# A change to a kernel

A Trainium2 kernel in raw Bass. Each change is traced through the code before it is run; then its result is given, and at the end why.

## The inputs

The reference program's inputs, by name, type and shape:

~~~text
x: float32 [32, 64, 1024]
itok_B_0_15: int32 [32]
L0_cond_weights: float32 [16, 64, 64]
L0_ffn_w_gate: float32 [8, 341, 128]
L0_ffn_w_up: float32 [8, 341, 128]
L0_ffn_w_down: float32 [8, 128, 341]
~~~

## The kernel

This version passes the check below. Parts that the changes do not touch are left out, as marked.

~~~python
import itertools
from contextlib import ExitStack
import concourse.bass as bass
from concourse import mybir
ALU = mybir.AluOpType
ACT = mybir.ActivationFunctionType
F32 = mybir.dt.float32
F16 = mybir.dt.float16
BF16 = mybir.dt.bfloat16
I32 = mybir.dt.int32
AX = mybir.AxisListType
P = 128
TOK = 256
# ... lines 14 to 17 left out
G2 = (-1, 1)
T2 = (-1, 1)
def octonion_signs():
    s = {(0, 0): 1}
    for i in range(1, 8):
        s[0, i] = 1
        s[i, 0] = 1
        s[i, i] = -1
    for a, b, c in TRIPLES:
        for x, y in ((a, b), (b, c), (c, a)):
            s[x, y] = 1
            s[y, x] = -1
    return [[s[i ^ k, i] for i in range(8)] for k in range(8)]
RHO = (1, 1, 1, 1, 1, 1, 1, -1)
# ... lines 32 to 37 left out
def plan():
    e = octonion_signs()
    part, q, pr, r = {}, {}, {}, {}
    for K in range(4):
# ... lines 42 to 65 left out
    for K in range(4):
        for h in range(2):
            total = {}
            def add(w, f, i):
                for j, s in w:
                    total[j, i] = total.get((j, i), 0) + s * f
# ... lines 72 to 83 left out
            assert {x: v for x, v in total.items() if v} == {(i ^ k, i): e[k][i] for i in range(8)}
    return q, pr, r
def down_plan():
    e = octonion_signs()
    corr = {}
    for h in range(2):
        for v in range(2):
            for K in range(4):
                for p in range(4):
                    j = K ^ p
                    given = RHO[K + 4 * h] * KAPPA[p + 4 * v] * F_SIGN[h, v][j] * sum(
                        parity(K & r) * parity(j & r) * parity(p & r) for r in range(4)) // 4
                    if given != e[K + 4 * h][p + 4 * v]:
                        assert (h, v, p) not in corr
                        corr[h, v, p] = (K, weight((j + 4 * (h ^ v), 8 * e[K + 4 * h][p + 4 * v])))
            assert sorted(corr[h, v, p][0] for p in range(4)) == [0, 1, 2, 3]
    return corr
def build(nc, x, cond, cond_w, w_gate, w_up, w_down, out, count):
    NB, C, D = x.shape
    NQ = w_gate.shape[1]
    NT = NB * C // TOK
    BPT = TOK // C
    assert D == 8 * P and 2 * C == P and w_gate.shape == w_up.shape == w_down.shape == (P, NQ, 8, P)
# ... lines 107 to 126 stand in the diff
    Y_PIECES = [slice(0, 4), slice(4, 8), slice(8, 14)]
    NY = len(Y_PIECES)
    wq, wpr, wr = plan()
    corr = down_plan()
# ... lines 131 to 133 left out
    order += [both(j, -1, -1) for j in range(1, 4)] + [both(j, -1, 1) for j in range(1, 4)]
    order += [weight((1, 1), (4, 1)), weight((6, 1), (7, 1)), weight((1, -1), (4, 1)), weight((6, 1), (7, -1))]
    order += [weight((4, 1)), weight((7, 1)), weight((4, -1))]
# ... lines 137 to 142 stand in the diff
    with ExitStack() as ctx:
        def sb(name, shape, dt):
# ... lines 145 to 151 stand in the diff
        y_f = sb("y_f", [P, NOP, TOK], F32)
        y_sq = sb("y_sq", [P, 8, TOK], BF16)
        h_op = sb("h_op", [P, NC, 2, 2, TOK], F16)
        z_op = sb("z_op", [P, NR, 2, 4, TOK], F16)
        h_f = sb("h_f", [P, NC, 2, TOK], F32)
        h_pairs = sb("h_pairs", [P, 2, 2, TOK], F32)
        z_f = sb("z_f", [P, 4, TOK], F32)
        x_in = sb("x_in", [P, SUB, D], F32)
        o_sb = sb("o_sb", [P, SUB, D], F32)
        cond_bd = sb("cond_bd", [P, SUB, P], F32)
        q_sb = sb("q_sb", [P, 2, TOK], F32)
        pu_sb = sb("pu_sb", [P, 2, 2, TOK], F32)
        p_sb, u_sb = pu_sb[:, 0], pu_sb[:, 1]
        ud_sb = sb("ud_sb", [P, SUB, 2, 2, P], F32)
        wd_sb = sb("wd_sb", [P, SUB, 2, 2, 2, P], F32)
        ident = sb("ident", [P, P], F16)
        ones = sb("ones", [P, P], F32)
        minus_ident = sb("minus_ident", [P, P], F16)
        ones_bf = sb("ones_bf", [P, P], BF16)
        idx_sb = sb("idx_sb", [1, NB], I32)
        small = sb("small", [P, 64], F32)
        ps = ctx.enter_context(nc.psum_tensor("ps", [P, 8, 512], F32))
        h_op_f32 = h_op[:].rearrange("p a b c t -> p (a b c t)").bitcast(F32)
# ... lines 175 to 189 left out
        scale = [col(7), col(8), col(9)]
# ... lines 191 to 209 left out
        def gate_scale(T):
            return of_tile(T, 7)
        def up_scale(T):
            return of_tile(T, 8)
        def down_scale(T):
            return of_tile(T, 9)
        Q_BANK, Y_BANK = 6, 7
        def bank_r(s, m):
            return ps[:, 3 * s + m, :].rearrange("p (h t) -> p h t", h=2)
# ... lines 219 to 224 stand in the diff
        bank_norm = ps[:, Y_BANK, 0:TOK]
        def totals(m):
            return ps[:, Y_BANK, TOK:TOK + 1] if m == 2 else ps[:, 3 + m, 0:NQ]
        bank_mix = ps[:, Y_BANK, :].rearrange("p (r o) -> p r o", r=4)
        def down_banks(s):
            return {"c0": ps[:, 3 * s, :].rearrange("p (k o) -> p k o", k=4),
                    "c1": ps[:, 3 * s + 1, :].rearrange("p (k o) -> p k o", k=4),
                    "u0": ps[:, 3 * s + 2, :].rearrange("p (r h o) -> p r h o", r=2, h=2),
                    "u1": ps[:, Q_BANK + s, :].rearrange("p (r h o) -> p r h o", r=2, h=2)}
        gate_loaded = [sem(f"gate_loaded_{w}") for w in range(NQ)]
        up_loaded = [sem(f"up_loaded_{w}") for w in range(NQ)]
# ... lines 236 to 247 left out
        total_ready = sem("total_ready")
        scale_ready = sem("scale_ready")
        fixed_scales = sem("fixed_scales")
# ... lines 251 to 256 stand in the diff
        y_done = sem("y_done")
        y_copied = sem("y_copied")
        y_squared = sem("y_squared")
# ... lines 260 to 265 left out
        q_copied = sem("q_copied")
        pr_done = sem("pr_done")
        gate_done = sem("gate_done")
        up_done = sem("up_done")
        p_ready = sem("p_ready")
        g_ready = sem("g_ready")
        u_ready = sem("u_ready")
        silu_ready = sem("silu_ready")
        h_ready = sem("h_ready")
# ... lines 275 to 280 stand in the diff
        z_ready_dve = sem("z_ready_dve")
        z_hi_ready = sem("z_hi_ready")
        z_lo_ready = sem("z_lo_ready")
# ... lines 284 to 288 left out
        w_added = sem("w_added")
        o_mixed = sem("o_mixed")
        o_ready = sem("o_ready")
# ... lines 292 to 300 stand in the diff
                    (slice(a, a + 1), signs[a]) for a in range(2)]
# ... lines 302 to 309 stand in the diff
            for r in range(4):
                r1, r0 = divmod(r, 2)
                terms = []
                for a in range(2):
                    first = 4 * (h ^ v) + 2 * a
                    sign = f[2 * a] * (1, parity(r1))[a]
                    other = parity(r0) if f[2 * a] == f[2 * a + 1] else -parity(r0)
                    terms += [(first, sign), (first + 1, sign * other)]
                mixes[h, v, r] = sorted(terms, key=lambda t: -t[1])
        MIXES = [(w, h, v) for w in range(NQ) for h, v in F_SIGN]
        assert len(MIXES) == len(MIX_AT)
        def back_to_outputs(eng, s, r0):
            o = o_sb[:, s, :].rearrange("p (h a b o) -> p h a b o", h=2, a=2, b=2)
            for h in range(2):
                for k0 in range(2):
                    signs = [RHO[4 * h + 2 * k1 + k0] * parity(k0 & r0) for k1 in range(2)]
                    k1_runs = [(slice(0, 2), signs[0])] if signs[0] == signs[1] else [
                        (slice(k1, k1 + 1), signs[k1]) for k1 in range(2)]
                    for k1, sign in k1_runs:
                        dst = o[:, h, k1, k0, :]
                        last = eng.tensor_tensor(dst, dst, wd_sb[:, s, k1, r0, h, :],
                                                 ALU.add if sign > 0 else ALU.subtract)
# ... lines 332 to 346 left out
        def _(sp):
# ... lines 348 to 355 left out
            def rows(T, s):
                return slice(T * TOK + s * P, T * TOK + (s + 1) * P)
            def load_residual(T, s):
                if T > 0:
                    sp.wait_ge(out_stored[s], 16 * T)
                sp.dma_start(o_sb[:, s, :], xr[rows(T, s), :]).then_inc(residual_loaded[s], 16)
            def store(T, s):
                sp.wait_ge(o_ready, SUB * T + s + 1)
                sp.dma_start(outr[rows(T, s), :], o_sb[:, s, :]).then_inc(out_stored[s], 16)
# ... lines 365 to 376 left out
            sp.wait_ge(down_c_ready, len(corr))
# ... lines 378 to 388 left out
            for h in range(2):
                cols = slice(h * D // 2, (h + 1) * D // 2)
                sp.wait_ge(c_added, SUB * NT + h)
                sp.dma_start(outr[rows(NT - 1, 1), cols], o_sb[:, 1, cols]).then_inc(out_stored[1], 16)
            for s in range(SUB):
                sp.wait_ge(out_stored[s], 16 * (NT + s))
        @block.gpsimd
        def _(pool):
# ... lines 397 to 402 left out
            for dst, value in ((ident, 1.0), (minus_ident, -1.0)):
                pool.affine_select(out=dst[:], in_=dst[:], compare_op=ALU.not_equal, fill=value, base=0,
                                   pattern=[[-1, P]], channel_multiplier=1).then_inc(ident_set, 1)
            def signed_add(dst, a, b, sign):
                return pool.tensor_tensor(dst, a, b, ALU.add if sign > 0 else ALU.subtract)
            def sum_y(T):
# ... lines 409 to 411 left out
                for lo, hi in ((0, 1), (1, 2), (2, 4)):
                    signed_add(y_f[:, 8 + lo:8 + hi], y_f[:, lo:hi], y_f[:, 4 + lo:4 + hi], TAU[lo]
                               ).then_inc(y_summed, 1)
                pool.wait_ge(y_summed, 5 * T + 3)
                for b in range(2):
                    signed_add(y_f[:, 12 + b], y_f[:, 8 + 2 * b], y_f[:, 9 + 2 * b], T2[b]
                               ).then_inc(y_summed, 1)
            assert TAU[2] == TAU[3]
# ... lines 420 to 425 stand in the diff
                pool.wait_ge(pairs_ready, n + 1)
                if k > 0:
# ... lines 428 to 435 stand in the diff
                if T > 0:
                    for s in range(SUB):
                        back(pool, T - 1, s)
                if T == 0:
                    pool.wait_ge(slots_built[1], NQ * NBUILD)
# ... lines 441 to 447 left out
                if T + 1 < NT:
                    sum_y(T + 1)
                for k in range(2, NR - 1):
                    round_of_z(T, k)
            back(pool, NT - 1, 0)
        @block.scalar
        def _(act):
            def copy_y(T, r):
# ... lines 456 to 458 left out
                act.activation(y_f[:, 2 * r:2 * r + 2, :], bank_y(T, r), ACT.Copy).then_inc(y_copied, 1)
# ... lines 460 to 462 left out
            def y_hi(T):
                act.wait_ge(scales_set, NS * T + 5)
                if T > 0:
                    act.wait_ge(pr_done, NC * T)
                    act.wait_ge(up_done, NC * T)
                for i, ops in enumerate(Y_PIECES):
                    if i == NY - 1:
                        act.wait_ge(y_summed, 5 * T + 5)
                    act.activation(y_op[:, ops, 0, :], y_f[:, ops], ACT.Copy, scale=y_up(T)
                                   ).then_inc(y_hi_ready, 1)
            def split_h(T, c):
                n, s = NC * T + c, c % 2
                act.wait_ge(h_ready, n + 1)
                if T > 0 and c == 0:
                    act.wait_ge(down_u_done, SUB * T)
# ... lines 478 to 489 stand in the diff
                else:
                    act.wait_ge(z_ready, (NR - 1) * T + k + 1)
                if T == 0 and k % 2 == 0:
                    for m in range(2):
# ... lines 494 to 500 stand in the diff
                if (c, half) in Y_AT_FIRST:
# ... lines 502 to 518 stand in the diff
                n = SUB * T + s
                act.wait_ge(down_u_done, n + 1)
                act.wait_ge(scales_set, NS * (T + 1))
                if T > 0:
                    act.wait_ge(wd_ready, n - 1)
                act.activation(ud_sb[:, s], down_banks(s)["u1"], ACT.Copy, scale=down_scale(T)).then_inc(ud_ready, 1)
            def mix_out(i):
                w, h, v = MIXES[i]
                act.wait_ge(down_mixed, i + 1)
                act.activation(down_u[:, w, v, :, h, :], bank_mix, ACT.Copy).then_inc(down_u_ready, 1)
            def sum_abs(n, src, size, dst):
                if n > 0:
                    act.wait_ge(abs_summed, n)
                act.activation(junk[:, 0:size], src, ACT.Abs, accum_out=dst).then_inc(abs_summed, 1)
            def sum_abs_of(m, w):
                act.wait_ge((gate_loaded, up_loaded)[m][w], 16)
                sum_abs(NQ * m + w, raw[m][w].rearrange("p j o -> p (j o)"), raw_n, abs_sum[m][:, w:w + 1])
            for w in range(NQ):
# ... lines 537 to 542 left out
            act.activation(warm, ones[:, 0:1], ACT.Silu)
            for w in range(NQ):
# ... lines 545 to 547 left out
            for w in range(NQ - 1):
# ... lines 549 to 551 left out
            sum_abs(2 * NQ - 1, raw_down_at, NQ * raw_n, abs_sum[2])
            corr_list = list(corr.items())
            per_chunk = -(-len(corr_list) // len(CORR_AFTER))
            for T in range(NT):
                for c in range(NC):
                    chunk(T, c)
                    if T == 0 and c in CORR_AFTER:
                        act.wait_ge(tern_ready[2], NQ)
                        i = per_chunk * CORR_AFTER.index(c)
                        for (h, v, p), (_, ((j, eight),)) in corr_list[i:i + per_chunk]:
                            act.activation(down_c[:, :, v, p, h, :], tern_down[:, :, j, :], ACT.Copy,
# ... lines 563 to 568 stand in the diff
                split_h(T, NC - 1)
                if T + 1 < NT:
                    y_hi(T + 1)
                for k in range(len(Z_LO_AFTER), NR):
# ... lines 573 to 576 left out
        def _(dve):
            def signed_add(dst, a, b, sign):
                return dve.tensor_tensor(dst, a, b, ALU.add if sign > 0 else ALU.subtract)
            def scales(m):
                dve.wait_ge(totals_ready, m + 1)
                src = totals(m)
                if m < 2:
                    dve.tensor_reduce(total[m], src, AX.X, ALU.add).then_inc(total_ready, 1)
                    dve.wait_ge(total_ready, m + 1)
                    src = total[m]
                for dst, f in ((scale[m], 1.0), (half[m], 0.5), (minus_half[m], -0.5)):
                    dve.tensor_scalar(dst, src, f / count, None, ALU.mult).then_inc(scale_ready, 1)
            def scales_of_ffn():
                dve.wait_ge(scale_ready, 6)
                dve.tensor_scalar(bound_scale, scale[0], scale[1], float(D), ALU.mult, ALU.mult).then_inc(
                    fixed_scales, 1)
                dve.tensor_scalar(up_top, scale[1], TOP_H, None, ALU.mult).then_inc(fixed_scales, 1)
            def scale_of_down():
                dve.wait_ge(scale_ready, 9)
                dve.tensor_scalar(down_top, scale[2], 0.25 / TOP_H, None, ALU.mult).then_inc(fixed_scales, 1)
            def ternary(m, w, dst, src, n):
                dve.wait_ge(scale_ready, 3 * (m + 1))
                dve.tensor_scalar(dst, src, minus_half[m], None, ALU.is_lt).then_inc(compared, 1)
                dve.wait_ge(compared, n + 1)
                dve.scalar_tensor_tensor(out=dst, in0=src, scalar=half[m], in1=dst, op0=ALU.is_gt,
# ... lines 602 to 619 stand in the diff
                scale_down(T)
            def y_scales(T):
                n = NS * T
# ... lines 623 to 628 left out
                dve.tensor_scalar(y_down(T), y_pow(T), SQRT_SHIFT / TOP_Y, 2.0 ** -64, ALU.mult, ALU.max
# ... lines 630 to 632 left out
                dve.tensor_scalar(gate_scale(T), y_down(T), scale[0], None, ALU.mult).then_inc(scales_set, 1)
            def h_scales(T):
                n = NS * T
                dve.wait_ge(fixed_scales, 2)
                dve.tensor_scalar(h_bound(T), y_norm2(T), bound_scale, 2.0 ** -100, ALU.mult, ALU.max
# ... lines 638 to 644 left out
                dve.tensor_scalar(up_scale(T), y_down(T), up_top, h_up(T), ALU.mult, ALU.mult
                                  ).then_inc(scales_set, 1)
            def scale_down(T):
                dve.wait_ge(fixed_scales, 3)
                dve.tensor_scalar(down_scale(T), h_pow(T), down_top, None, ALU.mult).then_inc(scales_set, 1)
            def y_lo(T, pieces=range(NY)):
                dve.wait_ge(scales_set, NS * T + 5)
                for i in pieces:
                    ops = Y_PIECES[i]
                    dve.wait_ge(y_hi_ready, NY * T + i + 1)
                    dve.scalar_tensor_tensor(out=y_op[:, ops, 1, :], in0=y_f[:, ops], scalar=y_up(T),
                                             in1=y_op[:, ops, 0, :], op0=ALU.mult, op1=ALU.subtract
                                             ).then_inc(y_ready, 1)
            def h_lo(T, c):
# ... lines 659 to 669 stand in the diff
                pair_up(signed_add, NR - 1, pu_sb).then_inc(pairs_ready_dve, 1)
                dve.wait_ge(pairs_ready_dve, T + 1)
                signed_add(z_dve[:, 0:2], pu_sb[:, 0], pu_sb[:, 1], 1)
                signed_add(z_dve[:, 2:4], pu_sb[:, 0], pu_sb[:, 1], -1).then_inc(z_ready_dve, 1)
            def add_p(dst, bank, m, K):
                pm = p_sb[:, m:m + 1, :]
                if GAM[K] > 0:
# ... lines 677 to 693 stand in the diff
                add_p(bank_r(s, 0), bank_r(s, 0), 0, K).then_inc(g_ready, 1)
                dve.wait_ge(up_done, n + 1)
                if n > 0:
                    dve.wait_ge(h_ready, n)
                add_p(u_sb[:], bank_r(s, 1), 1, K).then_inc(u_ready, 1)
                if c == 0:
                    dve.wait_ge(scales_set, NS * T + 9)
                dve.wait_ge(silu_ready, n + 1)
                dve.wait_ge(u_ready, n + 1)
                dve.scalar_tensor_tensor(out=bank_r(s, 0), in0=u_sb[:], scalar=up_scale(T), in1=bank_r(s, 0),
                                         op0=ALU.mult, op1=ALU.mult).then_inc(h_ready, 1)
            def add_down(T, s, halves=(0, 1)):
# ... lines 706 to 708 left out
                dve.wait_ge(down_c_done, n + 1 + (halves[0] if T == NT - 1 else 0))
                o = o_sb[:, s, :].rearrange("p (h k o) -> p h k o", h=2, k=4)
                for h in halves:
                    last = dve.scalar_tensor_tensor(out=o[:, h], in0=down_banks(s)[f"c{h}"], scalar=down_scale(T),
                                                    in1=o[:, h], op0=ALU.mult, op1=ALU.add)
                last.then_inc(c_added, 1)
            def mix_down(T, s):
# ... lines 716 to 720 left out
                for k1 in range(2):
                    last = dve.scalar_tensor_tensor(out=wd_sb[:, s, k1], in0=down_banks(s)["u0"],
                                                    scalar=down_scale(T), in1=ud_sb[:, s], op0=ALU.mult,
                                                    op1=ALU.subtract if k1 else ALU.add)
                last.then_inc(wd_ready, 1)
# ... lines 726 to 732 left out
            dve.wait_ge(up_loaded[NQ - 1], 16)
# ... lines 734 to 743 left out
            for T in range(NT):
                for c in range(NC):
# ... lines 746 to 750 left out
                    if T == 0:
# ... lines 752 to 754 left out
                            build_table(*TABLE_AFTER[c])
                        if c in DOWN_AFTER:
                            w = DOWN_AFTER[c]
# ... lines 758 to 767 stand in the diff
                for k in range(len(Z_LO_AFTER), NR):
                    z_lo(T, k)
                if T + 1 < NT:
                    y_lo(T + 1)
                if T + 1 < NT:
# ... lines 773 to 776 left out
            T = NT - 1
# ... lines 778 to 780 left out
            dve.wait_ge(residual_loaded[1], 16 * NT)
            dve.wait_ge(wd_ready, SUB * NT)
# ... lines 783 to 789 left out
        def _(pe):
            def sum_abs(m):
                pe.wait_ge(abs_summed, (NQ, 2 * NQ - 1, 2 * NQ)[m])
# ... lines 793 to 795 left out
            def mix(i):
# ... lines 797 to 803 left out
                for r in range(4):
                    for t, (j, sign) in enumerate(mixes[h, v, r]):
                        mm = pe.matmul(bank_mix[:, r, :], (ident if sign > 0 else minus_ident)[:], tern_down[:, w, j, :],
                                       start=(r == 0 and t == 0), stop=(t == 3), skip_group_check=True)
                mm.then_inc(down_mixed, 1)
            def y_round(T, r):
# ... lines 810 to 822 left out
                for i in range(2):
                    for s in range(SUB):
                        f = P * (2 * r + i)
                        mm = pe.matmul(bank_y(T, r)[:, i, P * s:P * s + P], x_in[:, s, f:f + P], cond_bd[:, s, :],
                                       start=True, stop=True)
                mm.then_inc(y_done, 1)
            def row_norms(T):
                pe.wait_ge(y_squared, 4 * T + 4)
# ... lines 831 to 840 stand in the diff
                K, q = CHUNKS[c]
                u = NU * T + c // 2
                if u > 0:
# ... lines 844 to 851 stand in the diff
                n, s = NC * T + c, c % 2
                if n >= 2:
# ... lines 854 to 865 stand in the diff
                    if n >= 2:
                        if m == 0:
                            pe.wait_ge(h_lo_ready, n - 1)
                            pe.wait_ge(h_copied, n - 1)
                        else:
                            pe.wait_ge(u_ready, n - 1)
# ... lines 872 to 879 stand in the diff
                    pe.wait_ge(y_ready, NY * T + 2)
                    own(T, c)
                    pe.wait_ge(y_ready, NY * T + 3)
# ... lines 883 to 896 left out
            def first_tile_at(c, half):
                if (c, half) in MIX_AT:
                    mix(MIX_AT.index((c, half)))
# ... lines 900 to 902 left out
                    row_norms(1)
            def down_c_of(w, halves=(0, 1)):
                for p in range(4):
# ... lines 906 to 917 stand in the diff
                begun = set() if first else set(names)
                ends = {bank: i for i, (bank, *_) in enumerate(products)}
                for i, (bank, place, operand, weights) in enumerate(products):
                    mm = pe.matmul(banks[bank][:, place], operand[:, P * s:P * s + P], weights,
                                   start=(bank not in begun), stop=(last and i == ends[bank]), skip_group_check=True)
                    begun.add(bank)
# ... lines 924 to 929 stand in the diff
                pe.wait_ge(p_ready, done - 1 + s)
            def last_down(T):
                n = NR * T
                down_banks_free(T, 0)
                pe.wait_ge(q_copied, NU * (T + 1))
                for w in range(2):
                    down_part(0, down_c_of(w), w == 0, False)
                    pe.wait_ge(z_lo_ready, n + 2 * w + 2)
# ... lines 938 to 942 left out
                pe.wait_ge(z_lo_ready, n + NR)
                down_part(0, down_u_of(2), False, True).then_inc(down_u_done, 1)
                down_part(1, down_u_of(2), False, True).then_inc(down_u_done, 1)
                for h in range(2):
                    for w in range(NQ):
                        mm = down_part(1, down_c_of(w, (h,)), w == 0, w == NQ - 1, (f"c{h}",))
                    mm.then_inc(down_c_done, 1)
            def down(T):
                n = SUB * T
                done = NC * (T + 1)
                if T == 0:
                    pe.wait_ge(down_c_ready, len(corr))
                    pe.wait_ge(down_u_ready, len(MIXES))
                for s in range(SUB):
                    down_banks_free(T, s)
                    if s == 0:
                        pe.wait_ge(q_copied, NU * (T + 1))
                    else:
                        pe.wait_ge(scales_set, NS * (T + 1) + 1)
                    for w in range(2):
                        down_part(s, down_c_of(w), w == 0, False)
                        pe.wait_ge(z_lo_ready, NR * T + 2 * w + 2)
                        down_part(s, down_u_of(w), w == 0, False)
                pe.wait_ge(h_lo_ready, done)
                for s in range(SUB):
                    down_part(s, down_c_of(2), False, True).then_inc(down_c_done, 1)
                pe.wait_ge(z_lo_ready, NR * (T + 1))
# ... lines 970 to 979 left out
            for T in range(NT):
                for c in range(NC):
# ... lines 982 to 986 left out
                    if 0 < T < NT - 1:
                        if c in Y_AFTER:
# ... lines 989 to 994 stand in the diff
                    last_down(T)
_INS = ["x", "itok_B_0_15", "L0_cond_weights", "L0_ffn_w_gate", "L0_ffn_w_up", "L0_ffn_w_down"]
def kernel(**inputs):
# ... lines 998 to 1001 left out
    def in_windows(a, axis):
        n = a.shape[axis]
# ... lines 1004 to 1010 stand in the diff
        inputs[name] = in_windows(_np.asarray(inputs[name]), 1).transpose(3, 1, 0, 2)
    inputs["L0_ffn_w_down"] = in_windows(_np.asarray(inputs["L0_ffn_w_down"]), 2).transpose(3, 2, 0, 1)
    nc = _bacc.Bacc("TRN2", target_bir_lowering=False, num_devices=1)
    arrays, args = {}, []
    for name in _INS:
        a = _np.ascontiguousarray(inputs[name])
        arrays[f"in_{name}_dram"] = a
        args.append(nc.dram_tensor(f"in_{name}_dram", a.shape, _mybir.dt.from_np(a.dtype), kind="ExternalInput").ap())
    args.append(nc.dram_tensor("out_dram", inputs["x"].shape, F32, kind="ExternalOutput").ap())
    build(nc, *args, count)
    r = _run(nc, [arrays], core_ids=[0])
    return r.results[0]["out_dram"]
~~~

## The check

Each version is built for the chip and then run in the instruction-level simulator with its race detector on. The run must end, and the outputs must be finite and agree with the reference within bounds. A version can fail by a data race, a semaphore race, a deadlock, NaN or inf, wrong values, a read of memory that it has not written, or a refusal by the build. The simulator fills memory that was never written with NaN and refuses most reads of bytes that still belong to an earlier tile.

## Change 1, to the kernel above

~~~diff
--- before.py
+++ after.py
@@ -107,20 +107,24 @@
     CHUNKS = [(K, w) for w in range(NQ) for K in range(4)]
     NC = len(CHUNKS)
     NU = NC // 2
+    MID, HALF, REST = 1, P // 2, P // 4
+    assert NQ == 3 and count // (8 * P) - 2 * P <= HALF + REST
+    ROWS = [P, HALF + REST, P]
     NR = 2 * NQ
     NOP = 14
     TOP_Y = float(2 ** 14)
     TOP_H = float(2 ** 14)
     SQRT_SHIFT = float(2 ** 64)
-    Y_AFTER = {1: 0, 2: 1, 4: 2, 5: 3}
-    NORM_AFTER = 7
+    Y_AFTER = {0: 0, 1: 1, 2: 2, 3: 3}
+    NORM_AFTER = 5
+    SCALES_AFTER = 8
     Y_AT_FIRST = {(1, 1): 0, (2, 1): 1, (3, 0): 2, (3, 1): 3}
     NORM_AT_FIRST = (4, 1)
     TERN_AFTER = {1: (1, 1), 3: (0, 2), 5: (1, 2)}
     TABLE_AFTER = {0: (0, 1), 2: (1, 1), 4: (0, 2), 6: (1, 2)}
     DOWN_AFTER = {0: 0, 6: 1, 7: 2}
     SCALES_AFTER_FIRST = 4
-    Z_LO_AFTER = {6: 0, 7: 1, 10: 2, 11: 3}
+    Z_LO_AFTER = {7: 0, 8: 1, 10: 2, 11: 3}
     Z_LO_AFTER_FIRST = {8: 0, 9: 1, 10: 2, 11: 3}
     CORR_AFTER = (8, 9, 10, 11)
     MIX_AT = [(c, half) for c in range(6, 12) for half in range(2)]
@@ -137,6 +141,11 @@
     slots = {w: n for n, w in enumerate(order)}
     assert set(slots) == {w[0] for w in [*wr.values(), *wpr.values()]} | set(wq.values())
     NSLOT = len(slots)
+    e_sign = octonion_signs()
+    KINDS = [[(1, 1), (1, -1), (-1, 1)], [(1, 1), (-1, -1), (-1, 1)]]
+    def direct_place(K, i):
+        j = K ^ i
+        return KINDS[j // 4].index((e_sign[K][i], e_sign[K + 4][i])), j
     NBUILD = 8
     xr = x.rearrange("b c t -> (b c) t")
     outr = out.rearrange("b c t -> (b c) t")
@@ -145,7 +154,9 @@
             return ctx.enter_context(nc.sbuf_tensor(name, shape, dt))
         def sem(name):
             return ctx.enter_context(nc.semaphore(name))
-        table = [sb("gate_table", [P, NSLOT, NQ, P], F16), sb("up_table", [P, NSLOT, NQ, P], F16)]
+        table = [sb("gate_table", [P, NSLOT, NQ - 1, P], F16), sb("up_table", [P, NSLOT, NQ - 1, P], F16)]
+        mid_table = sb("mid_table", [P, NSLOT, 2, HALF], F16)
+        direct = sb("direct", [P, 3, 8, 2, 2, REST], F16)
         down_u = sb("down_u", [P, NQ, 2, 4, 2, P], F16)
         down_c = sb("down_c", [P, NQ, 2, 4, 2, P], F16)
         y_op = sb("y_op", [P, NOP, 2, TOK], F16)
@@ -219,6 +230,12 @@
         def bank_pr(s):
             return ps[:, 3 * s + 2, :].rearrange("p (m t) -> p m t", m=2)
         bank_q = ps[:, Q_BANK, :].rearrange("p (m t) -> p m t", m=2)
+        def bank_mid(K):
+            return ps[:, (0, 3, 1, 4)[K], :].rearrange("p (h t) -> p h t", h=2)
+        def bank_mid_pr(K):
+            return ps[:, 3 * (K % 2) + 2, :].rearrange("p (i t) -> p i t", i=2)[:, K // 2]
+        def bank_rest(i):
+            return ps[:, 3 * i, :].rearrange("p (k t) -> p k t", k=2)
         def bank_y(T, r):
             n = [Y_BANK, 0, 1, 2][r] if T == 0 else Y_BANK
             return ps[:, n, :].rearrange("p (i t) -> p i t", i=2)
@@ -251,6 +268,7 @@
         compared = sem("compared")
         tern_ready = [sem("gate_tern_ready"), sem("up_tern_ready"), sem("down_tern_ready")]
         slots_built = [sem("gate_slots_built"), sem("up_slots_built")]
+        direct_built = sem("direct_built")
         down_mixed = sem("down_mixed")
         down_c_ready = sem("down_c_ready")
         down_u_ready = sem("down_u_ready")
@@ -275,6 +293,12 @@
         h_hi_ready = sem("h_hi_ready")
         h_copied = sem("h_copied")
         h_lo_ready = sem("h_lo_ready")
+        rest_done = sem("rest_done")
+        rest_silu_ready = sem("rest_silu_ready")
+        rest_h_ready = sem("rest_h_ready")
+        rest_hi_ready = sem("rest_hi_ready")
+        rest_copied = sem("rest_copied")
+        rest_lo_ready = sem("rest_lo_ready")
         pairs_ready = sem("pairs_ready")
         z_ready = sem("z_ready")
         pairs_ready_dve = sem("pairs_ready_dve")
@@ -292,9 +316,10 @@
         NS = 10
         z_dve = h_f[:, NC - 4:NC, 1, :]
         def z_of(k):
-            return z_dve if k == NR - 1 else z_f[:]
+            return z_dve if k == NR - 1 else z_f[0:ROWS[k // 2]]
         def pair_up(add, k, pairs):
             w, v = divmod(k, 2)
+            n_rows = ROWS[w]
             for r0 in range(2):
                 signs = [KAPPA[2 * a + 1 + 4 * v] * parity(r0) for a in range(2)]
                 a_runs = [(slice(0, 2), signs[0])] if signs[0] == signs[1] else [
@@ -302,8 +327,8 @@
                 for a, sign in a_runs:
                     c = 4 * w + 2 * a.start
                     n = a.stop - a.start
-                    op = add(pairs[:, a, r0, :], h_f[:, c:c + 2 * n - 1:2, v, :],
-                             h_f[:, c + 1:c + 2 * n:2, v, :], sign)
+                    op = add(pairs[0:n_rows, a, r0, :], h_f[0:n_rows, c:c + 2 * n - 1:2, v, :],
+                             h_f[0:n_rows, c + 1:c + 2 * n:2, v, :], sign)
             return op
         mixes = {}
         for (h, v), f in F_SIGN.items():
@@ -420,6 +445,8 @@
             def round_of_z(T, k):
                 n = (NR - 1) * T + k
                 pool.wait_ge(h_copied, NC * T + 4 * (k // 2) + 4)
+                if k // 2 == MID:
+                    pool.wait_ge(rest_copied, 2 * T + 2)
                 if n > 0:
                     pool.wait_ge(z_ready, n)
                 pair_up(signed_add, k, h_pairs).then_inc(pairs_ready, 1)
@@ -428,8 +455,9 @@
                     pool.wait_ge(z_lo_ready, NR * T + k)
                 elif T > 0:
                     pool.wait_ge(z_lo_ready, NR * T)
-                signed_add(z_f[:, 0:2], h_pairs[:, 0], h_pairs[:, 1], 1)
-                signed_add(z_f[:, 2:4], h_pairs[:, 0], h_pairs[:, 1], -1).then_inc(z_ready, 1)
+                z, pairs = z_of(k), h_pairs[0:ROWS[k // 2]]
+                signed_add(z[:, 0:2], pairs[:, 0], pairs[:, 1], 1)
+                signed_add(z[:, 2:4], pairs[:, 0], pairs[:, 1], -1).then_inc(z_ready, 1)
             pool.wait_ge(slots_built[0], NBUILD)
             sum_y(0)
             for T in range(NT):
@@ -478,12 +506,36 @@
                 if T == 0 and c % 4 == 0:
                     act.wait_ge(tern_ready[0], c // 4 + 1)
                     act.wait_ge(tern_ready[1], c // 4 + 1)
-                act.activation(h_op[:, c, :, 0, :], bank_r(s, 0), ACT.Copy).then_inc(h_hi_ready, 1)
+                mid = CHUNKS[c][1] == MID
+                rows = slice(0, HALF) if mid else slice(0, P)
+                bank = (bank_mid(CHUNKS[c][0]) if mid else bank_r(s, 0))[rows]
+                act.activation(h_op[rows, c, :, 0, :], bank, ACT.Copy).then_inc(h_hi_ready, 1)
                 if T > 0 and c % 4 == 0:
                     act.wait_ge(pairs_ready, (NR - 1) * (T - 1) + min(2 * (c // 4) + 2, NR - 1))
                     if c == NC - 4:
                         act.wait_ge(z_lo_ready, NR * T)
-                act.activation(h_f[:, c], bank_r(s, 0), ACT.Copy).then_inc(h_copied, 1)
+                act.activation(h_f[rows, c], bank, ACT.Copy).then_inc(h_copied, 1)
+            def rest_silu(T, i):
+                n = 2 * T + i
+                act.wait_ge(rest_done, n + 1)
+                if i == 0:
+                    act.wait_ge(g_ready, NC * T + 8)
+                else:
+                    act.wait_ge(h_ready, NC * T + 8)
+                act.activation(pu_sb[0:HALF, i], bank_rest(i)[HALF:P], ACT.Copy)
+                gate = bank_rest(i)[0:HALF]
+                act.activation(gate, gate, ACT.Silu, scale=gate_scale(T)[0:HALF]).then_inc(rest_silu_ready, 1)
+            def split_rest(T, i):
+                act.wait_ge(rest_h_ready, 2 * T + i + 1)
+                slots_of_i = slice(4 * MID + 2 * i, 4 * MID + 2 * i + 2)
+                for h in range(2):
+                    last = act.activation(h_op[HALF:HALF + REST, slots_of_i, h, 0, :],
+                                          bank_rest(i)[REST * h:REST * h + REST], ACT.Copy)
+                last.then_inc(rest_hi_ready, 1)
+                for h in range(2):
+                    last = act.activation(h_f[HALF:HALF + REST, slots_of_i, h, :],
+                                          bank_rest(i)[REST * h:REST * h + REST], ACT.Copy)
+                last.then_inc(rest_copied, 1)
             def z_hi(T, k):
                 if k == NR - 1:
                     act.wait_ge(z_ready_dve, T + 1)
@@ -494,7 +546,7 @@
                         act.wait_ge(slots_built[m], NBUILD * min(NQ, k + 2))
                     if k > 0:
                         act.wait_ge(tern_ready[2], NQ)
-                act.activation(z_op[:, k, 0], z_of(k), ACT.Copy).then_inc(z_hi_ready, 1)
+                act.activation(z_op[0:ROWS[k // 2], k, 0], z_of(k), ACT.Copy).then_inc(z_hi_ready, 1)
             def first_tile_at(c, half):
                 if (c, half) in MIX_AT:
                     mix_out(MIX_AT.index((c, half)))
@@ -502,17 +554,29 @@
                     copy_y(1, Y_AT_FIRST[c, half])
             def chunk(T, c):
                 n, u, s = NC * T + c, NU * T + c // 2, c % 2
+                K, w = CHUNKS[c]
                 if s == 0:
                     act.wait_ge(q_done, u + 1)
                     if n > 0:
                         act.wait_ge(p_ready, n)
-                    act.activation(q_sb[:], bank_q, ACT.Copy).then_inc(q_copied, 1)
-                if c > 0:
+                    if w == MID:
+                        act.activation(q_sb[:, K // 2], bank_q[:, K // 2], ACT.Copy).then_inc(q_copied, 1)
+                    else:
+                        act.activation(q_sb[:], bank_q, ACT.Copy).then_inc(q_copied, 1)
+                if c == 4 * (MID + 1):
+                    split_rest(T, 1)
+                elif c > 0:
                     split_h(T, c - 1)
                 if T == 0:
                     first_tile_at(c, 0)
                 act.wait_ge(g_ready, n + 1)
-                act.activation(bank_r(s, 0), bank_r(s, 0), ACT.Silu, scale=gate_scale(T)).then_inc(silu_ready, 1)
+                if w == MID:
+                    act.wait_ge(h_ready, n)
+                    act.activation(u_sb[0:HALF], bank_mid(K)[HALF:P], ACT.Copy).then_inc(u_ready, 1)
+                    gate = bank_mid(K)[0:HALF]
+                    act.activation(gate, gate, ACT.Silu, scale=gate_scale(T)[0:HALF]).then_inc(silu_ready, 1)
+                else:
+                    act.activation(bank_r(s, 0), bank_r(s, 0), ACT.Silu, scale=gate_scale(T)).then_inc(silu_ready, 1)
                 if T == 0:
                     first_tile_at(c, 1)
             def copy_down(T, s):
@@ -563,6 +627,11 @@
                                            scale=float(eight)).then_inc(down_c_ready, 1)
                     if 0 < T < NT - 1 and c in Y_AFTER:
                         copy_y(T + 1, Y_AFTER[c])
+                    if c == 4 * MID + 3:
+                        split_h(T, c)
+                        rest_silu(T, 0)
+                        split_rest(T, 0)
+                        rest_silu(T, 1)
                     z_after = Z_LO_AFTER if T > 0 else Z_LO_AFTER_FIRST
                     if c in z_after:
                         z_hi(T, z_after[c])
@@ -602,18 +671,30 @@
                                          op1=ALU.subtract).then_inc(tern_ready[m], 1)
             def build_table(m, w):
                 t, built = tern[m][w], slots_built[m]
+                rows = slice(0, HALF) if w == MID else slice(0, P)
                 def to(a, n):
-                    return table[m][:, a:a + n, w, :]
+                    return mid_table[:, a:a + n, m, :] if w == MID else table[m][:, a:a + n, w // 2, :]
                 dve.wait_ge(tern_ready[m], w + 1)
-                signed_add(to(0, 4), t[:, 0:4], t[:, 4:8], 1).then_inc(built, 1)
-                signed_add(to(4, 4), t[:, 0:4], t[:, 4:8], -1).then_inc(built, 1)
-                signed_add(to(14, 2), t[:, 4:7:2], t[:, 1:8:6], 1).then_inc(built, 1)
-                signed_add(to(16, 2), t[:, 4:7:2], t[:, 1:8:6], -1).then_inc(built, 1)
-                dve.tensor_scalar(to(18, 2), t[:, 4:8:3], 1.0, None, ALU.mult).then_inc(built, 1)
-                dve.tensor_scalar(to(20, 1), t[:, 4:5], -1.0, None, ALU.mult).then_inc(built, 1)
+                signed_add(to(0, 4), t[:, 0:4, rows], t[:, 4:8, rows], 1).then_inc(built, 1)
+                signed_add(to(4, 4), t[:, 0:4, rows], t[:, 4:8, rows], -1).then_inc(built, 1)
+                signed_add(to(14, 2), t[:, 4:7:2, rows], t[:, 1:8:6, rows], 1).then_inc(built, 1)
+                signed_add(to(16, 2), t[:, 4:7:2, rows], t[:, 1:8:6, rows], -1).then_inc(built, 1)
+                dve.tensor_scalar(to(18, 2), t[:, 4:8:3, rows], 1.0, None, ALU.mult).then_inc(built, 1)
+                dve.tensor_scalar(to(20, 1), t[:, 4:5, rows], -1.0, None, ALU.mult).then_inc(built, 1)
                 dve.wait_ge(built, NBUILD * w + 2)
                 dve.tensor_scalar(to(8, 3), to(1, 3), -1.0, None, ALU.mult).then_inc(built, 1)
                 dve.tensor_scalar(to(11, 3), to(5, 3), -1.0, None, ALU.mult).then_inc(built, 1)
+                if w == MID:
+                    for h in range(2):
+                        for high in range(2):
+                            src = t[:, 4 * (h ^ high):4 * (h ^ high) + 4, HALF:HALF + REST]
+                            signs = [kind[h] for kind in KINDS[high]]
+                            for sign in (1, -1):
+                                kinds = [k for k in range(3) if signs[k] == sign]
+                                step = kinds[-1] - kinds[0] or 1
+                                dst = direct[:, kinds[0]:kinds[-1] + 1:step, 4 * high:4 * high + 4, m, h, :]
+                                dve.tensor_scalar(dst, src.rearrange("p (a j) o -> p a j o", a=1).broadcast_to(
+                                    [P, len(kinds), 4, REST]), float(sign), None, ALU.mult).then_inc(direct_built, 1)
             def scales_of_tile(T):
                 y_scales(T)
                 h_scales(T)
@@ -659,11 +740,28 @@
                 n, s = NC * T + c, c % 2
                 dve.wait_ge(h_hi_ready, n + 1)
                 dve.wait_ge(h_copied, n + 1)
-                dve.tensor_tensor(h_op[:, c, :, 1, :], bank_r(s, 0), h_op[:, c, :, 0, :], ALU.subtract
+                mid = CHUNKS[c][1] == MID
+                rows = slice(0, HALF) if mid else slice(0, P)
+                bank = (bank_mid(CHUNKS[c][0]) if mid else bank_r(s, 0))[rows]
+                dve.tensor_tensor(h_op[rows, c, :, 1, :], bank, h_op[rows, c, :, 0, :], ALU.subtract
                                   ).then_inc(h_lo_ready, 1)
+            def rest_h(T, i):
+                dve.wait_ge(rest_silu_ready, 2 * T + i + 1)
+                gate = bank_rest(i)[0:HALF]
+                dve.scalar_tensor_tensor(out=gate, in0=pu_sb[0:HALF, i], scalar=up_scale(T)[0:HALF], in1=gate,
+                                         op0=ALU.mult, op1=ALU.mult).then_inc(rest_h_ready, 1)
+            def rest_lo(T, i):
+                dve.wait_ge(rest_copied, 2 * T + i + 1)
+                slots_of_i = slice(4 * MID + 2 * i, 4 * MID + 2 * i + 2)
+                for h in range(2):
+                    last = dve.tensor_tensor(h_op[HALF:HALF + REST, slots_of_i, h, 1, :],
+                                             bank_rest(i)[REST * h:REST * h + REST],
+                                             h_op[HALF:HALF + REST, slots_of_i, h, 0, :], ALU.subtract)
+                last.then_inc(rest_lo_ready, 1)
             def z_lo(T, k):
                 dve.wait_ge(z_hi_ready, NR * T + k + 1)
-                dve.tensor_tensor(z_op[:, k, 1], z_of(k), z_op[:, k, 0], ALU.subtract).then_inc(z_lo_ready, 1)
+                dve.tensor_tensor(z_op[0:ROWS[k // 2], k, 1], z_of(k), z_op[0:ROWS[k // 2], k, 0],
+                                  ALU.subtract).then_inc(z_lo_ready, 1)
             def last_round_of_z(T):
                 dve.wait_ge(h_copied, NC * (T + 1))
                 dve.wait_ge(h_ready, NC * (T + 1))
@@ -677,17 +775,44 @@
                     return dve.tensor_tensor(dst, bank, pm.broadcast_to([P, 2, TOK]), ALU.add)
                 signed_add(dst[:, 0], bank[:, 0], p_sb[:, m], 1)
                 return signed_add(dst[:, 1], bank[:, 1], p_sb[:, m], -1)
+            def mid_chunk(T, c):
+                n, u = NC * T + c, NU * T + c // 2
+                K, bank = CHUNKS[c][0], bank_mid(CHUNKS[c][0])
+                dve.wait_ge(q_copied, u + 1)
+                dve.wait_ge(pr_done, n + 1)
+                if K == 0:
+                    dve.wait_ge(u_ready, n)
+                else:
+                    dve.wait_ge(g_ready, n)
+                signed_add(p_sb[:, 0], bank_mid_pr(K), q_sb[:, K // 2], G2[K // 2] if K % 2 else 1).then_inc(p_ready, 1)
+                h_lo(T, c - 1)
+                dve.wait_ge(p_ready, n + 1)
+                dve.wait_ge(gate_done, n + 1)
+                dve.wait_ge(up_done, n + 1)
+                add_p(bank, bank, 0, K).then_inc(g_ready, 1)
+                dve.wait_ge(silu_ready, n + 1)
+                dve.wait_ge(u_ready, n + 1)
+                gate = bank[0:HALF]
+                dve.scalar_tensor_tensor(out=gate, in0=u_sb[0:HALF], scalar=up_scale(T)[0:HALF], in1=gate,
+                                         op0=ALU.mult, op1=ALU.mult).then_inc(h_ready, 1)
             def chunk(T, c):
+                if CHUNKS[c][1] == MID:
+                    mid_chunk(T, c)
+                    return
                 n, u = NC * T + c, NU * T + c // 2
                 K, s = CHUNKS[c][0], c % 2
                 dve.wait_ge(q_copied, u + 1)
                 dve.wait_ge(pr_done, n + 1)
-                if n > 0:
+                if c == 4 * (MID + 1):
+                    dve.wait_ge(rest_h_ready, 2 * (T + 1))
+                elif n > 0:
                     dve.wait_ge(u_ready, n)
                 if T > 0 and c == 0:
                     dve.wait_ge(z_ready_dve, T)
                 signed_add(p_sb, bank_pr(s), q_sb[:], G2[K // 2] if K % 2 else 1).then_inc(p_ready, 1)
-                if c > 0:
+                if c == 4 * (MID + 1):
+                    rest_lo(T, 1)
+                elif c > 0:
                     h_lo(T, c - 1)
                 dve.wait_ge(p_ready, n + 1)
                 dve.wait_ge(gate_done, n + 1)
@@ -758,10 +883,15 @@
                             ternary(2, w, tern_down[:, w], raw_down[w], next(n_tern))
                     if T == 0 and c == SCALES_AFTER_FIRST:
                         scales_of_tile(1)
+                    if c == 4 * MID + 3:
+                        h_lo(T, c)
+                        rest_h(T, 0)
+                        rest_lo(T, 0)
+                        rest_h(T, 1)
                     z_after = Z_LO_AFTER if T > 0 else Z_LO_AFTER_FIRST
                     if c in z_after:
                         z_lo(T, z_after[c])
-                    if T > 0 and T + 1 < NT and c == NORM_AFTER + 1:
+                    if T > 0 and T + 1 < NT and c == SCALES_AFTER:
                         scales_of_tile(T + 1)
                 h_lo(T, NC - 1)
                 last_round_of_z(T)
@@ -831,10 +961,11 @@
                 for i in range(8):
                     mm = pe.matmul(bank_norm, ones_bf[:], y_sq[:, i, :], start=(i == 0), stop=(i == 7))
                 mm.then_inc(norm_done, 1)
-            def group(dst, m, terms):
-                for i, (slot, q, op) in enumerate(terms):
+            def group(dst, m, q, terms):
+                for i, (slot, op) in enumerate(terms):
+                    weights = mid_table[:, slot] .rearrange("p m o -> p (m o)") if q == MID else table[m][:, slot, q // 2, :]
                     for e in range(2):
-                        mm = pe.matmul(dst, table[m][:, slot, q, :], y_op[:, op, e, :],
+                        mm = pe.matmul(dst, weights, y_op[:, op, e, :],
                                        start=(i == 0 and e == 0), stop=(i == len(terms) - 1 and e == 1))
                 return mm
             def shared_pair(T, c):
@@ -844,8 +975,8 @@
                     pe.wait_ge(q_copied, u)
                 if T > 0 and c == 0:
                     pe.wait_ge(ud_ready, SUB * (T - 1) + 1)
-                for m in range(2):
-                    mm = group(bank_q[:, m], m, [(slots[wq[K // 2, b]], q, 12 + b) for b in range(2)])
+                for m in [K // 2] if q == MID else range(2):
+                    mm = group(bank_q[:, m], m, q, [(slots[wq[K // 2, b]], 12 + b) for b in range(2)])
                 mm.then_inc(q_done, 1)
             def shared(T, c):
                 K, q = CHUNKS[c]
@@ -854,12 +985,46 @@
                     pe.wait_ge(p_ready, n - 1)
                 if T > 0 and c < 2:
                     pe.wait_ge(wd_ready, SUB * (T - 1) + c + 1)
-                for m in range(2):
-                    mm = group(bank_pr(s)[:, m], m, [(slots[wpr[K, b][0]], q, 8 + wpr[K, b][1]) for b in range(2)])
+                terms = [(slots[wpr[K, b][0]], 8 + wpr[K, b][1]) for b in range(2)]
+                if q == MID:
+                    mm = group(bank_mid_pr(K), None, q, terms)
+                else:
+                    for m in range(2):
+                        mm = group(bank_pr(s)[:, m], m, q, terms)
                 mm.then_inc(pr_done, 1)
+            def mid_own(T, c):
+                n, K = NC * T + c, CHUNKS[c][0]
+                if K < 2:
+                    pe.wait_ge(h_lo_ready, n - 1)
+                    pe.wait_ge(h_copied, n - 1)
+                else:
+                    pe.wait_ge(u_ready, n - 3)
+                for h in range(2):
+                    mm = group(bank_mid(K)[:, h], None, MID, [(slots[wr[h, K, p][0]], wr[h, K, p][1]) for p in range(4)])
+                    mm.then_inc(up_done if h else gate_done, 1)
+            def direct_weights(K, i):
+                kind, j = direct_place(K, i)
+                return direct[:, kind, j].rearrange("p m h o -> p (m h o)")
+            def rest(T, i):
+                pe.wait_ge(h_lo_ready, NC * T + 4 * MID + i + 1)
+                pe.wait_ge(h_copied, NC * T + 4 * MID + i + 1)
+                if T == 0:
+                    pe.wait_ge(direct_built, 16)
+                for k in range(2):
+                    for j in range(8):
+                        for e in range(2):
+                            mm = pe.matmul(bank_rest(i)[:, k], direct_weights(2 * i + k, j), y_op[:, j, e, :],
+                                           start=(j == 0 and e == 0), stop=(j == 7 and e == 1))
+                mm.then_inc(rest_done, 1)
             def own(T, c):
                 K, q = CHUNKS[c]
                 n, s = NC * T + c, c % 2
+                if q == MID:
+                    mid_own(T, c)
+                    return
+                if 0 <= c - 4 * (MID + 1) < 2:
+                    pe.wait_ge(rest_lo_ready, 2 * T + c - 4 * (MID + 1) + 1)
+                    pe.wait_ge(rest_copied, 2 * T + c - 4 * (MID + 1) + 1)
                 if T > 0 and c < 2:
                     pe.wait_ge(c_added, SUB * (T - 1) + c + 1)
                 for m in range(2):
@@ -872,8 +1037,8 @@
                     if T == 0 and c % 4 == 0:
                         pe.wait_ge(slots_built[m], NBUILD * (q + 1))
                     for h in range(2):
-                        mm = group(bank_r(s, m)[:, h], m, [(slots[wr[h, K, p][0]], q, wr[h, K, p][1])
-                                                           for p in range(4)])
+                        mm = group(bank_r(s, m)[:, h], m, q, [(slots[wr[h, K, p][0]], wr[h, K, p][1])
+                                                              for p in range(4)])
                     mm.then_inc(up_done if m else gate_done, 1)
             def gate_up(T, c):
                 if c == 0:
@@ -906,12 +1071,13 @@
                     for v in range(2):
                         for e in range(2):
                             for h in halves:
-                                yield (f"c{h}", corr[h, v, p][0], h_op[:, 4 * w + p, v, e], down_c[:, w, v, p, h])
+                                yield (f"c{h}", corr[h, v, p][0], h_op[0:ROWS[w], 4 * w + p, v, e],
+                                       down_c[0:ROWS[w], w, v, p, h])
             def down_u_of(w):
                 for v in range(2):
                     for e in range(2):
                         for r in range(4):
-                            yield f"u{r // 2}", r % 2, z_op[:, 2 * w + v, e, r], down_u[:, w, v, r]
+                            yield f"u{r // 2}", r % 2, z_op[0:ROWS[w], 2 * w + v, e, r], down_u[0:ROWS[w], w, v, r]
             def down_part(s, products, first, last, names=("c0", "c1", "u0", "u1")):
                 banks = down_banks(s)
                 products = list(products)
@@ -924,6 +1090,7 @@
                 return mm
             def down_banks_free(T, s):
                 done = NC * (T + 1)
+                pe.wait_ge(rest_lo_ready, 2 * (T + 1))
                 pe.wait_ge(h_lo_ready, done - 1 + s)
                 pe.wait_ge(h_copied, done - 1 + s)
                 pe.wait_ge(u_ready, done - 1 + s)
@@ -989,6 +1156,9 @@
                             y_round(T + 1, Y_AFTER[c])
                         if c == NORM_AFTER:
                             row_norms(T + 1)
+                    if c == 4 * MID + 3:
+                        for i in range(2):
+                            rest(T, i)
                 if T + 1 < NT:
                     down(T)
                 else:
@@ -1004,7 +1174,7 @@
         pad = [(0, 0)] * 3
         pad[axis] = (0, -n % P)
         a = _np.pad(a, pad)
-        return a.reshape(*a.shape[:axis], -1, P, *a.shape[axis + 1:])
+        return a.reshape(*a.shape[:axis], -1, P, *a.shape[axis + 1:]).take([0, 2, 1], axis)
     count = inputs["L0_ffn_w_gate"].size
     inputs = dict(inputs)
     for name in ("L0_ffn_w_gate", "L0_ffn_w_up"):
~~~

### Trace

Step 1. The hunks in order.
- Constants: MID, HALF=64, REST=32, ROWS=[128,96,128]; the Y, norm and z schedules move.
- KINDS and direct_place.
- SBUF: the tables drop to NQ-1 windows; mid_table and direct are new.
- PSUM views: bank_mid on banks 0,3,1,4; bank_mid_pr on halves of 2 and 5; bank_rest on 0 and 3.
- Semaphores: direct_built and six rest_* ones.
- z_of and pair_up are limited to ROWS; Pool gains a rest_copied wait.
- ACT: split_h by rows, rest_silu, split_rest, the mid branch of chunk.
- DVE: build_table, h_lo, rest_h, rest_lo, z_lo, mid_chunk, and new calls after c=7.
- PE: group, shared, mid_own, rest, own, down operands, down_banks_free.
- Host: windows are taken in order [0,2,1].

Step 2. Space. Before: tables 2·21·3·256 = 32256 B. After: 21504 + 21·2·64·2 = 5376 + 3·8·2·2·32·2 = 6144, or 33024, growth 768. The printed allocations sum to 33024 + 24576 (down_u, down_c) + 28672 (y_op, y_f) + 4096 + 73728 (h_op, z_op, h_f) + 8192 + 16384 + 1024 + 2048 + 4096 + 4096 + 8192 + 1536 small ones = 209664 B plus idx_sb. The Trainium skill on SBUF gives about 208 KiB usable, 212992 B. About 3.3 KB stays free. Lines 175 to 189 are left out.

Step 3. Does `direct` get every byte, and does 16 match? Signs per (high,h): high 0, h 0 gives (1,1,-1); h 1 gives (1,-1,1); high 1, h 0 gives (1,-1,-1); h 1 gives (1,-1,1). Both signs occur each time, so 2·2·2 = 8 writes per m and 16 in all, matching `direct_built, 16`. For {0,2} the step is 2, and the slice 0:3:2 is right. The source block 4·(h^high) plus j%4 equals j^(4h), the weight for output K+4h and input i. Whether every sign pair lies in KINDS depends on TRIPLES, which is left out; a missing one would raise at `.index`.

Step 4. Mid banks on PE. c=4 (K=0, bank 0) waits h_lo_ready and h_copied n-1 = 3, chunk 2, the last user of bank 0. c=5 uses bank 3 and waits 4, chunk 3. c=6 uses bank 1 and waits u_ready n-3 = 3, so chunk 2's up read is done. c=7 uses bank 4 and waits 4. For T=1 each value rises by 12. Halves of banks 2 and 5: shared at c=6 waits p_ready 5, so DVE has finished reading chunk 4's half before PE writes the same bank.

Step 5. Lost wait: mid_own has no `slots_built`. Can c=4 of tile 0 read an unbuilt mid_table? build_table(1,1) runs on DVE after chunk 2; h_lo(0,2) is inside chunk 3, later on that FIFO. mid_own's `h_lo_ready, n - 1` = 3 therefore follows the table writes. shared_pair waits only q_copied 2 and shared only p_ready 3, neither late enough alone. The order of shared and own for c>0, and any wait there, is in lines 883 to 896, left out. The printed lines show no certain fault; if own is first, the h_lo_ready wait closes it.

Step 6. Mid chunk data. p_sb[:,0] gets 128 rows, gate in 0:64 and up in 64:128, matching `(m o)` weights. add_p corrects both in one pass with one PSUM input. ACT waits g_ready n+1 and h_ready n, copies rows 64:128 to u_sb[0:64], then applies Silu to rows 0:64. DVE waits silu_ready and u_ready n+1. u_ready now comes from ACT for c 4 to 7 and from DVE elsewhere. The first ACT one (5) follows h_ready 4, which follows u_ready 4; the DVE one at c=8 follows `dve.wait_ge(h_ready, n)`. The increments form one chain, so no wait is met by the wrong one.

Step 7. p_sb and u_sb reuse. rest_silu(0) overwrites p_sb rows 0:64 after g_ready 8, when all four mid additions have read it. rest_silu(1) overwrites u_sb after h_ready 8. Chunk 8 rewrites both after rest_h_ready 2(T+1). The reuse is ordered.

Step 8. Does the exchange after c=7 deadlock? PE rest(0) waits h_lo_ready 5, rest(1) waits 6; DVE gives both in chunks 5 and 6. ACT: split_h(7) needs h_ready 8, then rest_silu(0), split_rest(0) (rest_h_ready 1), rest_silu(1). DVE: h_lo(7), rest_h(0), rest_lo(0) (rest_copied 1), rest_h(1). Each wait is fed by an earlier item of the other queue. At c=8 ACT copies q (p_ready 8), then split_rest(1) on rest_h_ready 2, already queued; DVE needs that q copy, then rest_lo(1). No cycle.

Step 9. Rest layout and legality. Bank rows are gate h0, gate h1, up h0, up h1, 32 each, columns k with K=2i+k. split_rest sends rows 32h to h_op[64:96, 4+2i:4+2i+2, h], shapes [32,2,256] on both sides. rest_lo reads one PSUM and one SBUF input; the Trainium skill's quadrant hazard concerns two SBUF inputs, so it does not apply. Starts are 0, 32 and 64.

Step 10. Bank release. own at c=8 and 9 waits rest_lo_ready and rest_copied 1 and 2 for banks 0 and 3. Banks 1 and 4 now hold mid K=2 and 3; the m=0 waits of n-1 = 7 and 8 on h_lo_ready and h_copied come first in PE order and cover them. down_banks_free adds rest_lo_ready 2(T+1).

Step 11. Rows 96 to 127 of window 1 are never written in h_f or z_f for the mid rounds. pair_up, z_of, z_hi, z_lo, down_c_of and down_u_of all stop at ROWS[1] = 96. Pool rounds 2 and 3 wait rest_copied 2T+2, so rows 64:96 exist. z_op written at T=0 may replace ternary data that the direct build reads; rest's direct_built 16 leads through rest_done to ACT's c=7 block, before z_hi at c=8.

Step 12. y_round(T+1,0) moves from c=1 to c=0. Bank 7 also holds u1 of down s=1, read by copy_down into ud_sb. At c=1 the wait `wd_ready, SUB*(T-1)+c+1` in shared covered that read; at c=0 it covers only s=0. y_round's own waits, lines 810 to 822, are left out, as is where copy_down is called. This is the largest open point, for the middle tiles only. Scales stay at c=8; norms at 5 keep a gap of two after the last copy.

Step 13. Host: `take([0,2,1])` permutes gate, up and down alike, putting the padded window at MID; the assert bounds its rows by 96. The contraction is unchanged.

Step 14. No printed line gives a certain failure. The ranked remainders are a bank 7 race in step 12, then an unbuilt table read in step 5, then KINDS. The riskiest new access is rest's overwrite of banks 0 and 3, closed by `pe.wait_ge(h_lo_ready, NC * T + 4 * MID + i + 1)` with the h_copied wait. The forecast is a pass.

Verdict before the run: it passes the check (chance of passing: 69 in 100).

### Result

The version passed the check.

## Why change 1 passed

A near version deadlocked:

~~~text
DeadlockException: Deadlock detected!
simulate(): machine quiescent with 12 timeline(s) still parked — deadlock:
  Core 0: ACT waits for DVE, DVE waits for ACT.
  Core 0: ACT is stuck at I-1583 (Activation, kernel.py:532): rest_h_ready (Sem156) is 2 and must be >= 3. DVE I-3113 (TensorScalarPtr, kernel.py:751) would add 1, but comes 3 instructions after I-3108, where DVE is stuck; 13 more instructions would add to it.
  Core 0: DVE is stuck at I-3108 (TensorTensor, kernel.py:763): z_hi_ready (Sem164) is 6 and must be >= 7. ACT I-1592 (Activation, kernel.py:549) would add 1, but comes 7 instructions after I-1583, where ACT is stuck; 41 more instructions would add to it.
[cut]
~~~

From that version to this one:

~~~diff
--- before.py
+++ after.py
@@ -884,7 +884,4 @@
                     if T == 0 and c == SCALES_AFTER_FIRST:
                         scales_of_tile(1)
-                    z_after = Z_LO_AFTER if T > 0 else Z_LO_AFTER_FIRST
-                    if c in z_after:
-                        z_lo(T, z_after[c])
                     if c == 4 * MID + 3:
                         h_lo(T, c)
@@ -892,4 +889,7 @@
                         rest_lo(T, 0)
                         rest_h(T, 1)
+                    z_after = Z_LO_AFTER if T > 0 else Z_LO_AFTER_FIRST
+                    if c in z_after:
+                        z_lo(T, z_after[c])
                     if T > 0 and T + 1 < NT and c == SCALES_AFTER:
                         scales_of_tile(T + 1)
~~~

The easiest place to break was the exchange after c=7 in tiles past the first. `Z_LO_AFTER = {7: 0, ...}` puts z round 0 at that same c. There ACT runs `split_h(T, c)`, `rest_silu(T, 0)`, `split_rest(T, 0)`, `rest_silu(T, 1)`, and only then `z_hi`. DVE must issue `rest_h(T, 0)`, on which `split_rest(T, 0)` waits, before `z_lo(T, z_after[c])`. The passing version issues `rest_h(T, 0)`, `rest_lo(T, 0)`, `rest_h(T, 1)`, and then `z_lo`.

The near version had the `z_lo` block before the `c == 4 * MID + 3` block. Its message fits T=1. DVE is stuck on z_hi_ready 6, needing 7, which is `NR * T + k + 1` with T=1, k=0. ACT is stuck on rest_h_ready 2, needing 3, which is `2 * T + i + 1` with T=1, i=0. `z_hi` stands behind `split_rest` on ACT, and `rest_h` stands behind `z_lo` on DVE, so each waits for the other.

Tile 0 got through because `Z_LO_AFTER_FIRST` starts at 8. The moved lines are the only difference. The rule comes from the code and the message: each engine issues in its written order, so two engines that feed each other must list the paired work in compatible orders.

The trace in hindsight. Step 8 decided it, and only in part. Its order of the rest calls is right, but it was run with tile 0 values (`rest_h_ready 2`, `p_ready 8`) and left out `z_hi` and `z_lo`, which join the exchange at c=7 for T > 0. That position is what the near version got wrong. Step 14 named the overwrite of banks 0 and 3 as riskiest and so missed it.

Steps 3, 5 and 12 rested on left-out lines (TRIPLES, the order of shared and own, the waits of y_round). The pass settles all three for the simulator: no failed index, no unbuilt table read and no bank 7 race was reported. What a chip does there is not run.

To carry over. When a change adds a two-way exchange between two engines inside a loop, list each engine's whole issue order at that trip for the first tile and for a later one, including existing work that a schedule table places at the same trip.
